# A change to a kernel

A Trainium2 kernel in Tile. Each change is traced through the code before it is run; then its result is given, and at the end why.

## The inputs

The reference program's inputs, by name, type and shape:

~~~text
x: float32 [32, 128, 32, 32]
L0_conv_weight: float32 [128, 128, 3, 3]
L0_conv_bias: float32 [128]
L1_conv_nin_w: float32 [128, 128]
L1_conv_bn1_g: float32 [128]
L1_conv_bn1_b: float32 [128]
L1_conv_bn1_m: float32 [128]
L1_conv_bn1_v: float32 [128]
L1_conv_in_proj_w: float32 [512, 128]
L1_conv_conv_w: float32 [256, 4]
L1_conv_conv_b: float32 [256]
L1_conv_x_proj_w: float32 [40, 256]
L1_conv_dt_proj_w: float32 [256, 8]
L1_conv_dt_proj_b: float32 [256]
L1_conv_A_log: float32 [256, 16]
L1_conv_D: float32 [256]
L1_conv_out_proj_w: float32 [128, 256]
L1_conv_nin2_w: float32 [128, 128]
L1_conv_bn2_g: float32 [128]
L1_conv_bn2_b: float32 [128]
L1_conv_bn2_m: float32 [128]
L1_conv_bn2_v: float32 [128]
L2_conv_conv1_w: float32 [8, 128]
L2_conv_conv1_b: float32 [8]
L2_conv_bn_g: float32 [8]
L2_conv_bn_b: float32 [8]
L2_conv_bn_m: float32 [8]
L2_conv_bn_v: float32 [8]
L2_conv_convh_w: float32 [128, 8]
L2_conv_convh_b: float32 [128]
L2_conv_convw_w: float32 [128, 8]
L2_conv_convw_b: float32 [128]
L2_conv_mlpx_w1: float32 [128, 128]
L2_conv_mlpx_b1: float32 [128]
L2_conv_mlpx_w2: float32 [128, 128]
L2_conv_mlpx_b2: float32 [128]
L2_conv_mlpy_w1: float32 [128, 128]
L2_conv_mlpy_b1: float32 [128]
L2_conv_mlpy_w2: float32 [128, 128]
L2_conv_mlpy_b2: float32 [128]
L2_conv_adjust_w: float32 [128, 256]
L2_conv_mx_in_w: float32 [512, 128]
L2_conv_mx_conv_w: float32 [256, 1, 4]
L2_conv_mx_conv_b: float32 [256]
L2_conv_mx_xproj_w: float32 [40, 256]
L2_conv_mx_dt_w: float32 [256, 8]
L2_conv_mx_dt_b: float32 [256]
L2_conv_mx_Alog: float32 [256, 16]
L2_conv_mx_D: float32 [256]
L2_conv_mx_out_w: float32 [128, 256]
L2_conv_my_in_w: float32 [512, 128]
L2_conv_my_conv_w: float32 [256, 1, 4]
L2_conv_my_conv_b: float32 [256]
L2_conv_my_xproj_w: float32 [40, 256]
L2_conv_my_dt_w: float32 [256, 8]
L2_conv_my_dt_b: float32 [256]
L2_conv_my_Alog: float32 [256, 16]
L2_conv_my_D: float32 [256]
L2_conv_my_out_w: float32 [128, 256]
L3_conv_pre_w: float32 [4, 128]
L3_conv_pre_b: float32 [4]
L3_conv_q_weights: float32 [2, 4, 3]
L3_conv_post_w: float32 [128, 4]
L3_conv_post_b: float32 [128]
~~~

## The kernel

This version passes the check below. Parts that the changes do not touch are left out, as marked.

~~~python
import math
from contextlib import ExitStack
import ml_dtypes
import numpy as np
import concourse.bacc as bacc
import concourse.bass as bass
import concourse.tile as tile
from concourse import mybir
from concourse.bass_utils import run_bass_kernel_spmd
F32 = mybir.dt.float32
BF16 = mybir.dt.bfloat16
AF = mybir.ActivationFunctionType
# ... lines 13 to 15 left out
P = 128
S = 32
HW = S * S
L = S + 3
DS = 16
DTR = 8
NQ = 4
# ... lines 23 to 34 left out
def constants():
    group = np.kron(np.eye(P // 4), np.full((4, 4), 0.25))
    ident = np.eye(P)
    combos = [(1, a, b, c) for a in (1, -1) for b in (1, -1) for c in (1, -1)]
    turns = np.zeros((NQ, 16))
    offset = np.zeros((16, 1))
# ... lines 41 to 44 left out
        offset[t] = 0.25 * (t // 8)
# ... lines 46 to 86 left out
def layout(i):
# ... lines 88 to 90 left out
    out = {
# ... lines 92 to 98 left out
        "nin": np.stack([g("L1_conv_nin_w").T, g("L1_conv_nin2_w").T], axis=1),
        "c1": g("L2_conv_conv1_w").T,
        "chw": np.stack([g("L2_conv_convh_w").T, g("L2_conv_convw_w").T], axis=1),
        "mlp": np.stack(
            [g(f"L2_conv_mlp{a}_w{j}").T for a in "xy" for j in (1, 2)], axis=1
        ),
        "adj": halves(g("L2_conv_adjust_w").T),
# ... lines 106 to 108 left out
        "post": g("L3_conv_post_w").T,
# ... lines 110 to 112 left out
    for name, args, flips in (
        ("m1", [g("L1_conv_" + k) for k in keys1], (False, True)),
        ("mx", [g("L2_conv_mx_" + k) for k in keys2], (False,)),
        ("my", [g("L2_conv_my_" + k) for k in keys2], (False,)),
    ):
        for k, v in mamba_arrays(*args, flips).items():
            out[f"{name}_{k}"] = v
    return {k: np.ascontiguousarray(v) for k, v in out.items()}
def back(ap):
# ... lines 122 to 128 stand in the diff
        return self.pool.tile(shape, dtype, tag=tag, name=name, bufs=self.BUFS.get(tag, 1))
class Mamba:
    def __init__(self, k, pool, name, variants):
        nc, d = k.nc, k.d
        self.zw = pool.tile([P, variants, 2 * P], F32, name=f"{name}_zw")
        self.xw = pool.tile([P, 2, P], F32, name=f"{name}_xw")
        self.dw = pool.tile([P, 2 * P], F32, name=f"{name}_dw")
        self.ow = pool.tile([P, variants, 2, P], F32, name=f"{name}_ow")
        self.pv = pool.tile([P, 2, 3 + DS], F32, name=f"{name}_pv")
        self.wc = pool.tile([P, variants, 4, 2 * P], F32, name=f"{name}_wc")
        self.na = pool.tile([P, 2, DS], F32, name=f"{name}_na")
# ... lines 140 to 146 stand in the diff
            nc.sync.dma_start(cw, d[f"{name}_cw"][:, t].to_broadcast([P, 2 * P]))
            for v in range(variants):
                nc.vector.tensor_tensor(self.wc[:, v, t], uw[:, v], cw, ALU.mult)
        nc.scalar.activation(self.na, self.pv[:, :, 3:], AF.Exp)
        nc.vector.tensor_scalar(self.na, self.na, -1.0, None, ALU.mult)
        for h in range(2):
            nc.vector.tensor_scalar(self.skip[:, h], k.ident, self.vec(2, h), None, ALU.mult)
    def vec(self, which, h):
        return self.pv[:, h, which : which + 1]
class Stage:
    def __init__(self, run, *, pe=0.0, act=0.0, pool=0.0, dve=0.0, takes=False, gap=1, at=0):
# ... lines 158 to 164 stand in the diff
        self.ch = min(512, T)
        self.chunks = [slice(c, c + self.ch) for c in range(0, T, self.ch)]
    def stages(self, at=0):
        k, m, v, T, ch = self.k, self.m, self.v, self.T, self.ch
        nc = k.nc
        n = len(self.chunks)
        blocks = [(h, c) for h in range(2) for c in range(n)]
        def new(tag, dtype=F32, halves=True):
            return k.work.tile([P, 2, T] if halves else [P, T], dtype, tag=tag, name=tag)
        def project(h, c, part):
            def run():
                if (h, c, part) == (0, 0, 0):
                    self.uc = new("uc")
                if part == 0:
                    self.ps = k.mm(ch)
                    k.open += 1
                ps = self.ps
                for j in (2 * part, 2 * part + 1):
                    nc.tensor.matmul(
                        self.view(ps), m.wc[:, v, j, h * P : (h + 1) * P], self.taps(j, c),
                        start=(j == 0), stop=(j == 3),
                    )
# ... lines 187 to 195 stand in the diff
        def small(c):
            def run():
                cs = self.chunks[c]
                ps = k.mm(ch)
                if c == 0:
                    self.dbl = new("dbl", halves=False)
                for h in range(2):
                    nc.tensor.matmul(ps, m.xw[:, h], self.uc[:, h, cs], start=(h == 0), stop=(h == 1))
                k.later(lambda: nc.scalar.copy(self.dbl[:, cs], ps))
            return run
# ... lines 206 to 211 stand in the diff
            self.w = new("sp_w")
            self.rest = self.w[:, 0]
        def split1():
            nc.gpsimd.tensor_tensor(self.rest[64:], self.dbl[64:], self.parts[64:], ALU.subtract)
        def split2():
            nc.gpsimd.tensor_copy(self.parts[64:], self.rest[64:])
        def split3():
            nc.gpsimd.tensor_tensor(self.rest[96:], self.rest[96:], self.parts[96:], ALU.subtract)
        def split4():
            nc.gpsimd.tensor_copy(self.parts[96:], self.rest[96:])
        def rate(h):
            def run():
                if h == 0:
                    self.dt, self.du, self.r = new("dt"), new("du"), new("sp_r")
                for c, cs in enumerate(self.chunks):
                    at = 32 * (2 * h + c)
                    ps = k.mm(ch)
                    nc.tensor.matmul(
                        ps, m.dw[at : at + 32, h * P : (h + 1) * P], self.dbl[at : at + 32, cs],
                        start=True, stop=True,
                    )
                    k.later(parted(h, cs, ps))
            return run
        def parted(h, cs, ps):
            def run():
                nc.scalar.activation(self.du[:, h, cs], ps, AF.Abs, bias=m.vec(1, h))
# ... lines 238 to 245 stand in the diff
                w = self.w[:, h]
                nc.scalar.activation(w, self.du[:, h], AF.Identity, bias=k.one)
                nc.scalar.activation(w, w, AF.Identity, bias=k.less)
            return run
        def total(what, h):
            out, a, b, op = {
                "lost": ("w", "w", "du", ALU.subtract), "rest": ("r", "r", "w", ALU.subtract),
                "dt": ("dt", "dt", "r", ALU.add), "du": ("du", "dt", "uc", ALU.mult),
            }[what]
            def run():
                o, a_, b_ = (getattr(self, t)[:, h] for t in (out, a, b))
                nc.gpsimd.tensor_tensor(o, a_, b_, op)
            return run
        def totals(what):
            return [Stage(total(what, h), pool=2.3) for h in range(2)]
        taken = [
            Stage(project(h, c, part), pe=1.75, act=0.7 + 2.6 * part * c, takes=part == 0, at=at - 14)
            for h, c in blocks for part in range(2)
# ... lines 264 to 275 stand in the diff
        nc = k.nc
        def gate(h, c):
            def run():
                if h == 0 and c == 0:
                    self.sz = k.work.tile([P, 2, T], F32, tag="sz", name="sz")
                cs = self.chunks[c]
                ps = k.mm(self.ch)
                nc.tensor.matmul(
                    self.view(ps), m.zw[:, self.v, h * P : (h + 1) * P], self.here(c),
# ... lines 285 to 291 stand in the diff
        return [
            Stage(gate(h, c), pe=0.9, act=0.6 + 2.6 * c, takes=True)
            for h in range(2) for c in range(len(self.chunks))
        ]
class Plan:
    RATES = (1.3, 1.9, 1.2, 0.6)
    def __init__(self, k):
        self.k, self.streams = k, []
        self.credit = list(self.RATES)
    def add(self, stages, start, end):
        if stages:
            self.streams.append({"left": list(stages), "last": start - 1, "start": start, "end": end})
    def slot(self, i):
        k = self.k
        self.credit = [min(c + r, 2.0 * r) for c, r in zip(self.credit, self.RATES)]
        def slack(s):
            return (s["end"] - i) / len(s["left"])
        for s in sorted((s for s in self.streams if s["start"] <= i), key=slack):
            stage = s["left"][0]
            if i < max(stage.at, s["last"] + stage.gap):
                continue
            if stage.takes and k.open > 1:
# ... lines 314 to 316 left out
            stage.run()
            self.credit = [c_ - c for c, c_ in zip(stage.cost, self.credit)]
            s["last"] = i
            s["left"].pop(0)
        late = [s for s in self.streams if s["left"] and s["end"] < i]
        assert not late, (i, [(s["start"], s["end"], len(s["left"])) for s in late])
        self.streams = [s for s in self.streams if s["left"]]
    def alone(self):
        k, i = self.k, 10**6
        while self.streams:
            for s in list(self.streams):
                if not k.sticky:
                    k.flush()
                s["left"].pop(0).run()
                if not s["left"]:
                    self.streams.remove(s)
            if not k.sticky:
                k.flush()
# ... lines 335 to 343 stand in the diff
        self.steps = steps
        for i in range(3):
            self.load(i)
        self.decay(0)
        self.decay(1)
        self.spread(0)
        self.input(0)
        for i in range(len(steps)):
            self.decay(i + 2)
            if not k.sticky:
                k.flush()
            self.spread(i + 1)
# ... lines 356 to 366 stand in the diff
        if not self.has(i):
            return
        k, (w, h, n) = self.k, self.steps[i]
        self.cc[i] = t = k.work.tile([P, w.T], F32, tag="cc", name="cc")
        k.nc.sync.dma_start(t, w.rows[n : n + 1].to_broadcast([P, w.T]))
    def decay(self, i):
        if not self.has(i):
# ... lines 374 to 379 stand in the diff
    def spread(self, i):
        if not self.has(i):
# ... lines 382 to 391 stand in the diff
        k.nc.vector.tensor_tensor(t, w.du[:, h], t, ALU.mult)
    def scan(self, i):
        k, (w, h, n) = self.k, self.steps[i]
        way = back if w.reverse else (lambda ap: ap)
        self.hh[i] = t = k.work.tile([P, w.T], F32, tag="hh", name="hh")
        k.nc.vector.tensor_tensor_scan(
            way(t), way(self.da.pop(i)), way(self.bu.pop(i)), 0.0, ALU.mult, ALU.add
        )
    def weigh(self, i):
        k, (w, h, n) = self.k, self.steps[i]
        t = self.hh[i]
        k.nc.gpsimd.tensor_tensor(t, t, self.cc.pop(i), ALU.mult)
    def add(self, i):
        if not self.has(i):
            return
        k, (w, h, n) = self.k, self.steps[i]
        nc, m = k.nc, w.m
        t = self.hh.pop(i)
        if n == 0:
            self.y = []
            for c, cs in enumerate(w.chunks):
                y = k.psy.tile([P, w.ch], F32, tag=f"y{c}", name=f"y{c}")
                self.y.append(y)
                nc.tensor.matmul(y, m.skip[:, h], w.uc[:, h, cs], start=True, stop=False)
                if not w.first:
                    nc.tensor.matmul(y, k.ident, self.carry[:, h, cs], start=False, stop=False)
        for y, cs in zip(self.y, w.chunks):
            nc.tensor.matmul(y, k.ident, t[:, cs], start=False, stop=(n == DS - 1))
        if n < DS - 1:
            return
        if not w.last:
            if h == 0:
                self.carry = k.work.tile([P, 2, w.T], F32, tag="carry", name="carry")
# ... lines 425 to 443 stand in the diff
    def flush(self):
        found, self.waiting, self.sticky = self.waiting, [], False
        for read in found:
            read()
    def group_stats(self, xt, pool, mv=None):
        nc = self.nc
        st = pool.tile([P, 2, 6], F32, tag="gn_st", name="gn_st")
        for j in range(2):
            nc.vector.bn_stats(st[:, j], xt[:, j * 512 : (j + 1) * 512])
        ag = pool.tile([P, 2], F32, tag="gn_ag", name="gn_ag")
        nc.vector.bn_aggr(ag, st.rearrange("p a b -> p (a b)"))
        if mv is None:
            mv = pool.tile([P, 2], F32, tag="gn_mv", name="gn_mv")
        ps = self.mm()
# ... lines 458 to 461 left out
        nc.vector.scalar_tensor_tensor(dv, dv, dv, ag[:, 1:2], ALU.mult, ALU.add)
        ps = self.mm()
        nc.tensor.matmul(ps[:, 0:1], self.group, dv, start=True, stop=True)
        nc.scalar.activation(dv, ps[:, 0:1], AF.Sqrt, bias=self.eps)
# ... lines 466 to 473 left out
        nc.scalar.activation(sc, v, AF.Sqrt, bias=self.eps[:rows])
# ... lines 475 to 483 left out
    def stats_stages(self, xt, pool, mv):
        nc = self.nc
        t = {}
        def sums():
            st = pool.tile([P, 2, 6], F32, tag="gn_st", name="gn_st")
# ... lines 489 to 494 left out
            nc.tensor.matmul(t["ps"][:, 0:1], self.group, t["ag"][:, 0:1], start=True, stop=True)
            self.later(spread)
        def spread():
            nc.vector.tensor_copy(mv()[:, 0:1], t["ps"][:, 0:1])
# ... lines 499 to 504 left out
            nc.tensor.matmul(t["ps"][:, 0:1], self.group, t["dv"], start=True, stop=True)
            self.later(deviation)
        def deviation():
            nc.vector.tensor_scalar(t["dv"], t["ps"][:, 0:1], 1e-5, None, ALU.add)
            nc.gpsimd.tensor_tensor(mv()[:, 1:2], t["dv"], self.power, ALU.pow)
        return [
            Stage(sums, dve=1.6), Stage(mean, pe=0.3, takes=True, gap=2),
            Stage(variance, pe=0.3, takes=True, gap=3),
        ]
    def run(self):
        tc, nc, d = self.tc, self.nc, self.d
        with ExitStack() as ctx:
            cst = ctx.enter_context(tc.tile_pool(name="cst", bufs=1))
            self.dram = ctx.enter_context(tc.tile_pool(name="dram", bufs=2, space=bass.MemoryType.DRAM))
            cbig = cst.tile([P, 2 * P], F32, name="cbig")
            nc.sync.dma_start(cbig, d["cbig"])
            self.group, self.ident = cbig[:, :P], cbig[:, P:]
            self.sel = cst.tile([P, DS, P], BF16, name="sel")
            nc.sync.dma_start(self.sel, d["sel"])
            self.vecs = cst.tile([P, len(VEC)], F32, name="vecs")
            nc.scalar.dma_start(self.vecs, d["vec"])
            self.eps = cst.tile([P, 1], F32, name="eps")
            nc.vector.memset(self.eps, 1e-5)
            self.one = cst.tile([P, 1], F32, name="one")
            nc.vector.memset(self.one, 1.0)
            self.less = cst.tile([P, 1], F32, name="less")
# ... lines 531 to 537 stand in the diff
                self.psm = scans.enter_context(tc.tile_pool(name="psm", bufs=2, space=PSUM))
                self.psb = scans.enter_context(tc.tile_pool(name="psb", bufs=2, space=PSUM))
# ... lines 540 to 545 stand in the diff
    def vec(self, name):
        i = VI[name]
        return self.vecs[:, i : i + 1]
    def images(self):
        tc, nc, d = self.tc, self.nc, self.d
        with ExitStack() as ctx:
            par = ctx.enter_context(tc.tile_pool(name="par", bufs=1))
            img = ctx.enter_context(tc.tile_pool(name="img", bufs=2))
# ... lines 554 to 558 left out
            bn = [
                self.fold_bn(par, f"bn{j}", *(self.vec(f"L1_conv_bn{j}_{c}") for c in "gbmv"), P)
# ... lines 561 to 570 left out
            def layer0(im):
                hpad = im.hpad
                def load():
                    im.xt = img.tile([P, HW], F32, tag="xt", name="xt")
# ... lines 575 to 577 left out
                    im.mv = img.tile([P, 2], F32, tag="gn_mv", name="gn_mv")
# ... lines 579 to 587 left out
                def conv(c, row):
                    def run():
                        if row == 0:
                            im.ps = self.mm()
                            self.open += 1
                        for jj in range(3):
                            nc.tensor.matmul(
                                im.ps.rearrange("p (h w) -> p h w", w=S), w0[:, 3 * row + jj],
                                xpad[:, 16 * c + row : 16 * c + row + 16, jj : jj + S],
                                start=(row == 0 and jj == 0), stop=(row == 2 and jj == 2),
                            )
                        if row == 2:
                            self.open -= 1
                            self.later(added(c, im.ps))
# ... lines 602 to 607 left out
                def normal():
                    im.g2 = img.tile([P, HW], F32, tag="tmp", name="g2")
                    normalized(im.g2, im.xt)
                def inner(c):
                    def run():
                        ps = self.mm()
                        nc.tensor.matmul(
                            ps, nin[:, 0], im.g2[:, c * 512 : (c + 1) * 512], start=True, stop=True
                        )
                        self.later(
                            lambda: nc.scalar.activation(
                                hpad[:, 3 + c * 512 : 3 + (c + 1) * 512], ps, AF.Relu,
                                bias=bn[0][1], scale=bn[0][0],
                            )
                        )
                    return run
                stats = self.stats_stages(lambda: im.xt, img, lambda: im.mv)
                return [
                    Stage(load), *stats, Stage(pad, act=1.2, gap=2),
                    *(Stage(conv(c, r), pe=2.6, takes=r == 0) for c in range(2) for r in range(3)),
                    *stats, Stage(normal, act=1.2, gap=2),
                    *(Stage(inner(c), pe=0.9, act=0.8, takes=True) for c in range(2)),
                ]
            def way_out(im, w):
                def run(c):
                    def run():
                        cs = slice(c * 512, (c + 1) * 512)
                        if w.v == 0 and c == 0:
                            im.o = img.tile([P, HW], F32, tag="tmp", name="o")
# ... lines 637 to 643 stand in the diff
                        self.later(
                            lambda: nc.vector.scalar_tensor_tensor(
                                into, ps, 0.25, had, ALU.mult, ALU.add
                            )
                        )
                    return run
                return [Stage(run(c), pe=1.75, dve=0.7, takes=True) for c in range(2)]
            def end(im):
                def inner(c):
                    def run():
                        cs = slice(c * 512, (c + 1) * 512)
                        ps = self.mm()
                        nc.tensor.matmul(ps, nin[:, 1], im.o[:, cs], start=True, stop=True)
                        self.later(
                            lambda: nc.scalar.activation(
                                im.o[:, cs], ps, AF.Relu, bias=bn[1][1], scale=bn[1][0]
                            )
                        )
                    return run
                def total():
                    nc.gpsimd.tensor_tensor(im.xt, im.xt, im.o, ALU.add)
                    nc.sync.dma_start(
                        self.x2[im.idx : im.idx + 1].rearrange("a p l -> p (a l)"), im.xt
                    )
                    im.st = img.tile([P, 2 * L + 2], F32, tag="means", name="st")
                    nc.gpsimd.memset(im.st, 0.0)
                def rows():
                    nc.vector.tensor_reduce(
                        im.st[:, 3:L], im.xt.rearrange("p (h w) -> p h w", w=S), AX.X, ALU.add
                    )
                def columns():
                    nc.vector.tensor_reduce(
                        im.st[:, L + 3 : 2 * L], im.xt.rearrange("p (h w) -> p w h", w=S),
                        AX.X, ALU.add,
                    )
                def means():
                    st, mv = im.st, im.st[:, 2 * L :]
# ... lines 681 to 689 stand in the diff
                    Stage(total, pool=2.4, gap=2), Stage(rows, dve=1.3, gap=2),
                    Stage(columns, dve=1.3), *stats, Stage(means, dve=0.5, gap=2),
                ]
            images, ways, plan = [], [], Plan(self)
            for j in range(self.n):
                im = Image()
                im.idx, im.hpad = j, hpads[j % 2]
                images.append(im)
                for v in range(2):
                    for r in range(2):
                        def taps(t, c, hp=im.hpad, r=r):
                            at = (6 - t if r else t) + c * 512
                            return hp[:, at : at + 512]
                        def here(c, hp=im.hpad):
                            return hp[:, 3 + c * 512 : 3 + (c + 1) * 512]
# ... lines 705 to 730 stand in the diff
                plan.alone()
    def attention(self, right):
        tc, nc, d = self.tc, self.nc, self.d
        T = self.n * S
        ch = min(512, T)
        per = ch // S
        with ExitStack() as ctx:
            par = ctx.enter_context(tc.tile_pool(name="par2", bufs=1))
            ms = [Mamba(self, par, "mx", 1), Mamba(self, par, "my", 1)]
# ... lines 740 to 750 left out
            self.circuit(right, par)
            view = lambda ps: ps.rearrange("p (n l) -> p n l", l=S)
            chunks = [(c, slice(c * ch, (c + 1) * ch)) for c in range(T // ch)]
            biases = [self.vec("L2_conv_convh_b"), self.vec("L2_conv_convw_b")]
            g8s, ways = [], []
            both8 = self.work.tile([8, 2, T], F32, tag="carry", name="g8")
            for a, m in enumerate(ms):
                def taps(t, c, a=a):
# ... lines 759 to 761 left out
                for c, cs in chunks:
                    ps = self.mm(ch)
                    nc.tensor.matmul(view(ps[:8]), c1, taps(3, c), start=True, stop=True)
                    nc.scalar.activation(g8[:, cs], ps[:8], AF.Gelu, bias=sh, scale=sc)
                ways.append(
                    Direction(
                        self, m, 0, taps, lambda c, taps=taps: taps(3, c), view, T, segment=S
                    )
                )
            def maps(a):
                def part(c, cs):
                    def run():
                        ps = self.mm(ch)
                        nc.tensor.matmul(ps, chw[:, a], g8s[a][:, cs], start=True, stop=True)
                        nc.scalar.activation(
                            self.maps[:, c * per : (c + 1) * per, a * S : (a + 1) * S],
                            view(ps), AF.Sigmoid, bias=biases[a],
                        )
                    return run
                return [Stage(part(c, cs), pe=0.9, act=0.7, takes=True) for c, cs in chunks]
            def out(a):
                axis = "xy"[a]
                t = {}
                def gate(c, cs):
                    if c == 0:
                        t[1] = self.work.tile([P, T], F32, tag="dbl", name="t1")
# ... lines 788 to 794 stand in the diff
                        lambda: nc.scalar.activation(t[1][:, cs], ps, AF.Sigmoid, bias=biases[a])
                    )
                def inner(c, cs):
                    if c == 0:
                        t[2] = self.work.tile([P, T], F32, tag="sp_r", name="t2")
                    ps = self.mm(ch)
                    nc.tensor.matmul(ps, mlp[:, 2 * a], t[1][:, cs], start=True, stop=True)
                    self.later(
                        lambda: nc.scalar.activation(
                            t[2][:, cs], ps, AF.Gelu, bias=self.vec(f"L2_conv_mlp{axis}_b1")
                        )
                    )
                def outer(c, cs):
                    ps = self.mm(ch)
                    nc.tensor.matmul(ps, mlp[:, 2 * a + 1], t[2][:, cs], start=True, stop=True)
                    self.later(
                        lambda: nc.scalar.activation(
                            self.maps[:, c * per : (c + 1) * per, (2 + a) * S : (3 + a) * S],
                            view(ps), AF.Identity, bias=self.vec(f"L2_conv_mlp{axis}_b2"),
                        )
                    )
                return [
                    Stage(lambda part=part, c=c, cs=cs: part(c, cs), pe=1.8, act=0.7, takes=True, gap=2 - c)
                    for part in (gate, inner, outer) for c, cs in chunks
                ]
            with tc.manual_schedule():
                each = Steps.SLOTS
                plan = Plan(self)
                ahead = ways[1].stages()
                done = 5 * T // ch
# ... lines 825 to 834 stand in the diff
    def sine(self, pool, name, turns, rows, cols):
        nc = self.nc
        k = pool.tile([rows, cols], F32, name=name)
        nc.vector.tensor_scalar(k, turns, MAGIC, None, ALU.add)
        nc.vector.tensor_scalar(k, k, MAGIC, None, ALU.subtract)
        nc.vector.tensor_tensor(turns, turns, k, ALU.subtract)
        nc.scalar.activation(turns, turns, AF.Sin, scale=TWO_PI)
    def circuit(self, keep, pool):
        nc, d = self.nc, self.d
        small = keep.tile([16, 65], F32, name="csmall")
        nc.sync.dma_start(small, d["csmall"])
        signs, offset, start, ez = small[:NQ, 0:16], small[:, 16:17], small[:, 17:33], small[:NQ, 33:65]
# ... lines 847 to 854 left out
        self.wt = keep.tile([P, 16], F32, name="wt")
        ps = self.mm()
# ... lines 857 to 859 left out
        ps = self.mm()
# ... lines 861 to 863 left out
        ps = self.mm()
# ... lines 865 to 875 left out
        sa, sb, st, ca, cb, ct = (ang[:, i] for i in range(6))
        u = pool.tile([16, 6, g], F32, name="u")
        for at, (x, y, neg) in enumerate(
            ((ca, ct, 1), (sa, ct, 1), (sa, ct, -1), (cb, st, 1), (cb, st, -1), (sb, st, 1))
        ):
# ... lines 881 to 891 left out
        for layer in range(2):
            for w in range(NQ):
# ... lines 894 to 898 left out
                for i in range(2):
                    for part in range(2):
                        dst = split(new, part, i)
                        begun = False
                        for j in range(2):
                            re, im, nim = (t[:, gate : gate + 1] for t in mats[i][j])
# ... lines 905 to 928 left out
    def tail(self):
        tc, nc, d = self.tc, self.nc, self.d
        with ExitStack() as ctx:
            par = ctx.enter_context(tc.tile_pool(name="par3", bufs=1))
            img = ctx.enter_context(tc.tile_pool(name="img3", bufs=3))
# ... lines 934 to 1002 left out
~~~

## The check

Each version is built for the chip and then run in the instruction-level simulator with its race detector on. The run must end, and the outputs must be finite and agree with the reference within bounds. A version can fail by a data race, a semaphore race, a deadlock, NaN or inf, wrong values, a read of memory that it has not written, or a refusal by the build. The simulator fills memory that was never written with NaN and refuses most reads of bytes that still belong to an earlier tile. Tile gives a tile its slot at its first write; tiles of one tag take their slots in the order in which the code first writes them, while other ready work may be reordered; a deadlock over slots is found when the kernel is built. The race detector takes semaphore waits and drains, with what follows from them, as order. Queue order serves between TensorE's matmuls and transposes, except in the row-tile case below; on another engine it does not order a compute instruction's write after an earlier compute instruction's read, whatever the distance. It also counts as data races, when nothing orders them, two engines on one PSUM bank and 32-partition quadrant, reads included; two matmuls from different row tiles of one tiling mode into one bank and quadrant; and two Pool instructions in which different Q7 cores both read or both write the same 16 partitions, the cores being counted from each operand's start partition. A wait on an engine's compute instruction covers its earlier compute instructions. Most reads of SBUF or PSUM bytes last written under another tensor's name are refused, padding included.

## Change 1, to the kernel above

~~~diff
--- before.py
+++ after.py
@@ -122,7 +122,9 @@
     step, count = ap.ap[-1]
     return bass.AP(ap.tensor, ap.offset + step * (count - 1), [*ap.ap[:-1], (-step, count)])
 class Work:
-    BUFS = {"uc": 2, "dt": 2, "du": 2, "parts": 2, "cc": 4, "da": 4, "hh": 3}
+    BUFS = {
+        "uc": 2, "dt": 2, "du": 2, "parts": 2, "cc": 3, "da": 4, "hh": 3, "bt": 2, "but": 2,
+    }
     def __init__(self, pool):
         self.pool = pool
     def tile(self, shape, dtype, tag, name):
@@ -140,7 +142,7 @@
         self.skip = pool.tile([P, 2, P], F32, name=f"{name}_skip")
         for key in ("zw", "xw", "dw", "ow", "pv"):
             nc.scalar.dma_start(getattr(self, key), d[f"{name}_{key}"])
-        uw = k.work.tile([P, variants, 2 * P], F32, name=f"{name}_uw", tag="gated")
+        uw = k.work.tile([P, variants, 2 * P], F32, name=f"{name}_uw", tag="sz")
         nc.sync.dma_start(uw, d[f"{name}_uw"])
         for t in range(4):
             cw = k.work.tile([P, 2 * P], F32, name=f"{name}_cw{t}", tag="cc")
@@ -158,7 +160,9 @@
         self.run, self.cost = run, (pe, act, pool, dve)
         self.takes, self.gap, self.at = takes, gap, at
 class Direction:
-    def __init__(self, k, m, v, taps, here, view, T, *, reverse=False, first=True, last=True, segment=None):
+    def __init__(self, k, m, v, taps, here, view, T, *, reverse=False, first=True, last=True, segment=None,
+                 turned=False):
+        self.turned = turned
         self.k, self.m, self.v, self.T = k, m, v, T
         self.taps, self.here, self.view = taps, here, view
         self.reverse, self.first, self.last, self.segment = reverse, first, last, segment
@@ -187,9 +191,7 @@
                 if part == 1:
                     k.open -= 1
                     k.later(
-                        lambda: nc.scalar.activation(
-                            self.uc[:, h, self.chunks[c]], ps, AF.Silu, bias=m.vec(0, h)
-                        ),
+                        lambda: k.silu(self.uc[:, h, self.chunks[c]], ps, bias=m.vec(0, h)),
                         more=c + 1 < n,
                     )
             return run
@@ -206,6 +208,17 @@
         def keep():
             self.rows = k.dram.tile([DS, T], F32, tag="rows", name="rows")
             nc.sync.dma_start(self.rows, self.dbl[:DS])
+        def turn():
+            ps = k.mm()
+            for b in range(T // P):
+                nc.tensor.matmul(
+                    ps[:, 32 * b : 32 * (b + 1)], self.dbl[32:64, b * P : (b + 1) * P],
+                    k.ident[32:64, 32:64], start=True, stop=True, is_transpose=True,
+                )
+            self.bt = k.work.tile([P, T // P, 32], F32, tag="bt", name="bt")
+            k.later(
+                lambda: nc.scalar.copy(self.bt.rearrange("p b n -> p (b n)"), ps[:, : T // 4])
+            )
         def split0():
             self.parts = new("parts", BF16, halves=False)
             nc.gpsimd.tensor_copy(self.parts, self.dbl)
@@ -238,8 +251,10 @@
                 nc.scalar.activation(self.r[:, h, cs], ps, AF.Relu, bias=m.vec(1, h))
             return run
         def expo():
+            k.exps()
             nc.scalar.activation(self.du, self.du, AF.Exp, scale=-1.0)
         def log():
+            k.exps()
             nc.scalar.activation(self.dt, self.du, AF.Ln, bias=k.one)
         def rounded(h):
             def run():
@@ -264,12 +279,34 @@
         ]
         small_ = [Stage(small(c), pe=1.75, act=0.6, takes=True, gap=1 if c else 3) for c in range(n)]
         return [
-            *taken, *small_, Stage(keep, gap=2), Stage(split0, pool=1.1),
+            *taken, *small_, Stage(keep, gap=2),
+            *([Stage(turn, pe=0.9, act=0.5, takes=True)] if self.turned else []),
+            Stage(split0, pool=1.1),
             Stage(rate(0), pe=1.2, act=2.8, takes=True, at=at + 1),
             Stage(split1, pool=2.3), Stage(rate(1), pe=1.2, act=2.8, takes=True),
             Stage(split2, pool=1.1), Stage(expo, act=1.9, gap=2), Stage(split3, pool=2.3),
             Stage(split4, pool=1.1), *(Stage(rounded(h), act=2.2) for h in range(2)),
-            *totals("lost"), Stage(log, act=4.5), *totals("rest"), *totals("dt"), *totals("du"),
+            *totals("lost"), Stage(log, act=1.9), *totals("rest"), *totals("dt"), *totals("du"),
+        ]
+    def turns(self):
+        k = self.k
+        nc, B = k.nc, self.T // P
+        def turn(h, g):
+            def run():
+                if (h, g) == (0, 0):
+                    self.dut = k.work.tile([P, 2, B, P], F32, tag="dut", name="dut")
+                ps = k.mm()
+                for b in range(4):
+                    at = (4 * g + b) * P
+                    nc.tensor.matmul(
+                        ps[:, b * P : (b + 1) * P], self.du[:, h, at : at + P], k.ident,
+                        start=True, stop=True, is_transpose=True,
+                    )
+                into = self.dut[:, h, 4 * g : 4 * g + 4].rearrange("p b d -> p (b d)")
+                k.later(lambda: nc.scalar.copy(into, ps))
+            return run
+        return [
+            Stage(turn(h, g), pe=0.5, act=0.6, takes=True) for h in range(2) for g in range(B // 4)
         ]
     def gates(self):
         k, m, T = self.k, self.m, self.T
@@ -285,7 +322,7 @@
                     start=True, stop=True,
                 )
                 k.later(
-                    lambda: nc.scalar.activation(self.sz[:, h, cs], ps, AF.Silu),
+                    lambda: k.silu(self.sz[:, h, cs], ps),
                     more=c + 1 < len(self.chunks),
                 )
             return run
@@ -335,9 +372,10 @@
         k.flush()
 class Steps:
     SLOTS = 2 * DS
+    TURNED = range(7, 2 * DS, 3)
     def __init__(self, k):
         self.k = k
-        self.cc, self.da, self.hh, self.bu = {}, {}, {}, {}
+        self.cc, self.da, self.hh, self.bu, self.but = {}, {}, {}, {}, {}
     def run(self, ways, plan):
         k = self.k
         steps = [(w, h, n) for w in ways for h in range(2) for n in range(DS)]
@@ -356,11 +394,14 @@
             self.scan(i)
             self.input(i + 1)
             plan.slot(i)
+            self.scale(i + 3)
             self.weigh(i)
             self.add(i - 1)
             self.load(i + 3)
         self.add(len(steps) - 1)
         k.flush()
+    def turned(self, i):
+        return self.steps[i][0].turned and i % self.SLOTS in self.TURNED
     def has(self, i):
         return 0 <= i < len(self.steps)
     def load(self, i):
@@ -374,6 +415,7 @@
             return
         k, (w, h, n) = self.k, self.steps[i]
         self.da[i] = t = k.work.tile([P, w.T], F32, tag="da", name="da")
+        k.exps()
         k.nc.scalar.activation(t, w.dt[:, h], AF.Exp, scale=w.m.na[:, h, n : n + 1])
         if w.segment:
             k.nc.gpsimd.memset(t[:, 0 :: w.segment], 0.0)
@@ -382,10 +424,25 @@
             return
         k, (w, h, n) = self.k, self.steps[i]
         self.bu[i] = t = k.psb.tile([P, w.T], F32, tag="bu", name="bu")
+        if self.turned(i):
+            but = self.but.pop(i)
+            for b in range(w.T // P):
+                k.nc.tensor.matmul(
+                    t[:, b * P : (b + 1) * P], but[:, b], k.ident,
+                    start=True, stop=True, is_transpose=True,
+                )
+            return
         for cs in w.chunks:
             k.nc.tensor.matmul(t[:, cs], k.sel[:, n], w.parts[:, cs], start=True, stop=True)
+    def scale(self, i):
+        if not self.has(i) or not self.turned(i):
+            return
+        k, (w, h, n) = self.k, self.steps[i]
+        self.but[i] = t = k.work.tile([P, w.T // P, P], F32, tag="but", name="but")
+        for b in range(w.T // P):
+            k.nc.scalar.activation(t[:, b], w.dut[:, h, b], AF.Copy, scale=w.bt[:, b, n : n + 1])
     def input(self, i):
-        if not self.has(i):
+        if not self.has(i) or self.turned(i):
             return
         k, (w, h, n) = self.k, self.steps[i]
         t = self.bu[i]
@@ -425,19 +482,25 @@
             for y, cs in zip(self.y, w.chunks):
                 nc.scalar.copy(self.carry[:, h, cs], y)
         else:
-            if h == 0:
-                w.gated = k.work.tile([P, 2, w.T], F32, tag="gated", name="gated")
             for y, cs in zip(self.y, w.chunks):
-                nc.vector.tensor_tensor(w.gated[:, h, cs], y, w.sz[:, h, cs], ALU.mult)
+                nc.vector.tensor_tensor(w.sz[:, h, cs], y, w.sz[:, h, cs], ALU.mult)
 class Kernel:
     def __init__(self, tc, d, out):
         self.tc, self.nc, self.d, self.out = tc, tc.nc, d, out
         self.n = out.shape[0]
         self.waiting, self.open, self.sticky = [], 0, False
+        self.plain = False
     def mm(self, cols=512):
         if len(self.waiting) + self.open > 1:
             self.flush()
         return self.psm.tile([P, cols], F32, tag="mm", name="mm")
+    def silu(self, *args, **kw):
+        self.nc.scalar.activation(*args, AF.Silu, **kw)
+        self.plain = False
+    def exps(self):
+        if not self.plain:
+            self.nc.scalar.preload_act_table_set("natural_log_exp_and_others")
+        self.plain = True
     def later(self, read, more=False):
         self.waiting.append(read)
         self.sticky = more
@@ -531,7 +594,7 @@
             nc.vector.memset(self.less, -1.0)
             self.power = cst.tile([P, 1], F32, name="power")
             nc.vector.memset(self.power, -0.5)
-            self.means = cst.tile([P, self.n, 2 * L + 2], F32, name="means")
+            self.stats = self.dram.tile([P, self.n, 2 * L + 2], F32, name="stats", bufs=1)
             self.x2 = self.dram.tile([self.n, P, HW], F32, name="x2", bufs=1)
             with ExitStack() as scans:
                 self.work = Work(scans.enter_context(tc.tile_pool(name="work", bufs=1)))
@@ -540,6 +603,8 @@
                 self.psy = scans.enter_context(tc.tile_pool(name="psy", bufs=1, space=PSUM))
                 self.images()
                 right = ctx.enter_context(tc.tile_pool(name="maps", bufs=1, side="right"))
+                self.means = right.tile([P, self.n, 2 * L + 2], F32, name="means")
+                nc.sync.dma_start(self.means, self.stats)
                 self.maps = right.tile([P, self.n, 4 * S], F32, name="maps")
                 self.attention(right)
             self.tail()
@@ -637,7 +702,7 @@
                         ps = self.mm()
                         for h in range(2):
                             nc.tensor.matmul(
-                                ps, m.ow[:, w.v, h], w.gated[:, h, cs], start=(h == 0), stop=(h == 1)
+                                ps, m.ow[:, w.v, h], w.sz[:, h, cs], start=(h == 0), stop=(h == 1)
                             )
                         into = im.o[:, cs]
                         had = into if w.v else im.hpad[:, 3 + c * 512 : 3 + (c + 1) * 512]
@@ -681,9 +746,7 @@
                     both = st[:, : 2 * L].rearrange("p (a l) -> p a l", a=2)[:, :, 3:]
                     nc.vector.tensor_scalar(both, both, 1.0 / S, mv[:, 0:1], ALU.mult, ALU.subtract)
                     nc.vector.tensor_scalar(both, both, mv[:, 1:2], None, ALU.mult)
-                    nc.vector.tensor_copy(
-                        self.means[:, im.idx : im.idx + 1].rearrange("p a b -> p (a b)"), st
-                    )
+                    nc.sync.dma_start(self.stats[:, im.idx], st)
                 stats = self.stats_stages(lambda: im.xt, img, lambda: im.st[:, 2 * L :])
                 return [
                     *(Stage(inner(c), pe=0.9, act=0.8, takes=True, gap=2 - c) for c in range(2)),
@@ -705,26 +768,28 @@
                         ways.append(
                             Direction(
                                 self, m, v, taps, here, lambda ps: ps, HW,
-                                reverse=bool(r), first=r == 0, last=r == 1,
+                                reverse=bool(r), first=r == 0, last=r == 1, turned=True,
                             )
                         )
             with tc.manual_schedule():
-                plan.add(layer0(images[0]) + ways[0].stages() + ways[1].stages()[:12], 0, 0)
+                plan.add(layer0(images[0]) + ways[0].stages() + ways[1].stages()[:11], 0, 0)
                 plan.alone()
                 each = Steps.SLOTS
                 for k, w in enumerate(ways):
                     j, q = divmod(k, 4)
                     at = k * each
+                    plan.add(w.turns(), max(at - 3, 0), at + 3)
                     if w.last:
-                        plan.add(w.gates(), at - 12, at + 14)
+                        plan.add(w.gates(), at - 11, at + 14)
                     if q == 2:
-                        plan.add(way_out(images[j], ways[k - 1]), at + 2, at + 20)
+                        plan.add(way_out(images[j], ways[k - 1]), at + 2, at + 14)
                     if q == 0 and j:
-                        plan.add(way_out(images[j - 1], ways[k - 1]) + end(images[j - 1]), at + 2, at + 28)
+                        plan.add(way_out(images[j - 1], ways[k - 1]), at + 2, at + 14)
+                        plan.add(end(images[j - 1]), at + 16, at + 34)
                     if q == 1 and j + 1 < self.n:
                         plan.add(layer0(images[j + 1]), at + 2, at + 48)
                     if k + 1 < len(ways):
-                        done = 0 if k else 12
+                        done = 0 if k else 11
                         plan.add(ways[k + 1].stages(at)[done:], at - 14, at + each - 5)
                 Steps(self).run(ways, plan)
                 plan.add(way_out(images[-1], ways[-1]) + end(images[-1]), 0, 0)
@@ -788,7 +853,7 @@
                     ps = self.mm(ch)
                     for h in range(2):
                         nc.tensor.matmul(
-                            ps, ms[a].ow[:, 0, h], ways[a].gated[:, h, cs], start=(h == 0), stop=False
+                            ps, ms[a].ow[:, 0, h], ways[a].sz[:, h, cs], start=(h == 0), stop=False
                         )
                     nc.tensor.matmul(ps, chw[:, a], g8s[a][:, cs], start=False, stop=True)
                     self.later(
@@ -825,10 +890,12 @@
                 plan.add(ways[0].stages() + ahead[:done], 0, 0)
                 plan.alone()
                 for a, w in enumerate(ways):
-                    plan.add(w.gates(), a * each + 1, a * each + 14)
+                    plan.add(w.gates(), a * (each + 8) + 1, a * each + 14)
                     plan.add(maps(a), a * each + 4, a * each + 28)
                 plan.add(ahead[done:], 1, each - 4)
-                plan.add(out(0), each + 2, 2 * each - 2)
+                way_out = out(0)
+                plan.add(way_out[: len(chunks)], each + 2, each + 7)
+                plan.add(way_out[len(chunks) :], each + 9, 2 * each - 2)
                 Steps(self).run(ways, plan)
                 plan.add(out(1), 0, 0)
                 plan.alone()
~~~

### Trace

1. Hunks in order.
 - `BUFS`: `cc` 4→3; new tags `bt` 2, `but` 2.
 - `Mamba`: `uw` moves from tag `gated` to `sz`.
 - `Direction`: flag `turned`.
 - `project`, `gate`: Silu through `k.silu`, which clears `k.plain`.
 - `turn`: 8 transposes of `dbl[32:64]` into an `mm` bank, copied to `bt` [128, 8, 32].
 - `expo`, `log`, `decay`: `k.exps()` preloads a table set.
 - `turns`: transposes of `du` into `dut` [128, 2, 8, 128], tag `dut`, one slot.
 - `Steps`: `TURNED = range(7, 32, 3)`; `scale(i + 3)` writes `but`; `spread` transposes `but` into `bu`; `input` skips turned steps.
 - `add`: gating in place in `sz`; tag `gated` disappears.
 - `means` becomes DRAM `stats`, reloaded on the right side.
 - Stage counts and plan windows.

2. Silu and the table preload. `exps` preloads only when `plain` is false; `silu` sets it false. Other functions (Relu, Abs, Identity, Copy, Gelu, Sigmoid) do not clear `plain`. The Trainium skill says the compiler back end puts a load before every activation that needs one, so a stale `plain` costs time, not values. Does Sigmoid or Gelu in attention leave Exp under a wrong set? The same insertion covers it. The set name is one the skill lists, holding exp and ln.

3. `turn` operands, T = 1024. Each transpose has input `dbl[32:64, 128 columns]`, identity `k.ident[32:64, 32:64]`, output [128, 32] at columns 32b. Start partitions agree at 32, K = 32, M = 128. Output columns reach 256, and the copy takes `ps[:, : T // 4]` = 256 columns into `bt` 8·32 = 256. All are fp32, so a transpose keeps the dtype. `ident` rows and columns 32..63 form an identity block.

4. Row tiles: these transposes sit on row tile 32 with K = 32, and `rate` matmuls use `at = 32 * (2 * h + c)`, row tiles 0, 32, 64, 96. Can two from different row tiles meet in one bank? Each `k.mm()` draws a slot of `psm` (2 bufs, [P,512] fp32 = one bank). A reused slot waits on the release of its earlier tile, whose reader on ScalarE has waited for its matmul. The 8 transposes of one `turn` share row tile 32. Other banks hold other tiles. Closed by one row tile per `mm` tile, one tile per bank, and the wait at slot reuse.

5. Which rows are B? `rows` takes `dbl[:DS]` for `cc`, so C is rows 0..15. `sel` over `parts` rows gives B via bf16 pieces: `split1` works on `[64:]` and `split3` on `[96:]`, so 32.., 64.. and 96.. plausibly hold pieces of the same projection: copies whose residuals are split. `rate` reads `dbl[at : at + 32]` for at = 0, 32, 64, 96, so each 32-row group also carries the 8 dt rows. Group rows 32..47 would then be B in full fp32 and 64.., 96.. repeats for bf16 residues, if rows 0..15 are C. `scale` uses `w.bt[:, b, n : n + 1]`, n in 0..15: B_n at row 32 + n. The weight layout and `sel` fill are left out. `parts[32:64]` stays the plain bf16 head, with remainders in 64 and 96, which matches B at group 1 onward.

6. `du` at `turns`. Final stage `total("du")` writes `du = dt * uc` on `du[:, h]`. `turns` of way k is planned at `max(at - 3, 0)`; the stages of way k end at `at + each_prev - 5`: `plan.add(ways[k + 1].stages(at)[done:], at - 14, at + each - 5)`, so for k+1 with at' = at + 32, the end is at' − 5. The assertion `s["end"] < i` in `slot` leaves no unfinished stream at i = at' − 4. Turns begin at at' − 3, after `du`. For way 0, `plan.alone()` emits `ways[0].stages()` wholly before.

7. `turns` end `at + 3`, 4 stages, gap 1: `last = start - 1`, runs at at−3, at−2, ... until at+3. First `scale` of a turned step: local 7 is scaled at loop i = at + 4 (`scale(i + 3)`). The last stage runs at i ≤ at + 3 or the assert fires. Does its copy flush by then? `k.flush()` at the head of trip at+4 runs `if not k.sticky`. If the last pending is sticky (gate c = 0 or project c = 0), the copy stays unflushed through that flush. Is this possible? `turn` copy appended at `later(..., more=False)`, then a later `later(..., more=True)` makes the whole list sticky; the copy would remain in `waiting`. `scale(at + 7)` at trip at+4 reads `dut[:, 0, b]` for all b of h = 0, since local 7 is h = 0. The h = 0 groups are the first two turns stages, the last two are h = 1.

8. Continue: the h = 0 stages are stages 1 and 2 of four. With end at+3 and slack ordering, stage 2 would run at latest at+1 (one per slot at gap 1), so its copy has trips at+2, at+3, at+4 and later `mm` calls to be flushed: `if len(self.waiting) + self.open > 1: self.flush()`. Stage 4 calls `mm`; between 2 and 4 the waiting copies exceed one and flush. h = 1 turned steps (local 16, 19, ...) scale much later. The closing line is that `mm` flush.

9. Could `way 0` turns fit? Start 0, `last = -1`, four slots among 0..3: exactly four trips, deadline end 3, assertion at i > 3 with `end < i`: evaluated at i = 4. Stages run at 0,1,2,3 or, since the check at i = 3 asks `3 < 3`, false, up to i = 3 only: at i = 4 the loop can still run before `late` is computed, because stages run first. So five slots 0..4 serve, four needed. At i = 4 `plan.slot(4)` precedes `scale(7)`, in `run`. Pressure on way 0: `layer0` of other images starts later; `ways[1].stages(0)` starts at −14 with 11 done and `gap`; slack of turns (3 − i)/4 is smallest, so it goes first. The `takes` test `k.open > 1`, and credit: pe 0.5, act 0.6 against rate 1.3 and 1.9; fine.

10. `stages[:11]` against 12: `taken` is 2·2·2 = 8 and `small_` is 2, `keep` is the 11th, `turn` the 12th, `split0` the 13th. Before: 12 ended at `split0`; now 11 stops after `keep`. Way 1's `turn` then runs in slots with `at + 1` for `rate(0)`. `dbl` has one slot, `uc` 2, `parts` 2. `dbl` of way 1 is written in `alone` after way 0's readers, all emitted earlier since their stages stand in one list. The `rows` DRAM pool has bufs 2. `bt` bufs 2: way k and k + 1 live together; way k+2's `turn` first write comes when? `taken` has `at=at - 14` and `keep` runs before `rate(0)` at at+1. Way k+1's stages get `at = k*each` and window from at − 14. Its `project` can therefore run at at − 14, and `turn` about at − 14 + 8 + ... = about at − 2. At that point `bt` of k − 1 (slots at−32..at−1) is still read by scales up to local step 31 = 28, scaled at local i 25 = at − 7. 28 is in `range(7, 32, 3)`: 7,10,...,28,31; 31 too: scaled at local 28 = at − 4.

11. Earliest `turn` of k+1: eight projects at gap 1 from at−14 run to at−7, `small(0)` with gap 3 at at−4, `small(1)` at−3, `keep` gap 2 at−1, `turn` at at. The last reader of `bt` k−1 is issued at trip at−4, so the write follows it. No slot cycle.

12. `dut` one slot: way k first writes at at−3; the prior way's last `scale` (local 31) is issued at trip at−4 in `self.scale(i + 3)`. At trip at−3 `plan.slot` runs after. The new copy, on ScalarE, comes after the old scales in the same queue; so slot wait is satisfied. This closes exactly.

13. `but` bufs 2: `scale(i+3)` at trip i, `spread(i+1)` pops at trip i+2 for step i+3. Turned steps are 3 apart within a way, and 31→39 across ways, so at most one or two live. `spread(0)` and `decay` prologue: step 0 and 1 not turned; 7 is scaled at trip 4. Is any turned step missed? No: 7 ≥ 3.

14. `spread` for a turned step: input `but[:, b]` [t 128, d 128] transposed to [d, t] in `bu[:, b*128...]`. `dut[:, h, b]` holds partition t, free d; `bt[:, b, n]` per t. Result is du[d,t]·B_n[t], the quantity `input` formed. `scan` reads `bu` from PSUM, with `da` SBUF: one PSUM input, legal. The old `input` wrote `t` as DVE in PSUM, or elsewhere? It wrote `tensor_tensor(t, w.du, t)` with `t = self.bu[i]` in PSUM, the same place. `bu` [P,1024] is two banks; each 128-column block lies inside one bank, since 512 = 4·128.

15. PSUM count: `psm` 2, `psb` 2·2 = 4, `psy` 2: eight. `k.mm()` default 512 columns is unchanged. Is transpose output fp32 with `is_transpose` from fp32 allowed? Input and output dtype agree, as the skill demands. `start=True` in a shared bank clears bits, not data; nothing accumulates in those banks.

16. `sz` in place: `add` multiplies `y` by `sz` into `sz`. Only last ways have `gates`, and `way_out` reads `ways[k - 1].sz` where `w` of q = 2 gives q = 1 (last). Single-slot `sz`: next gates begin `at - 11`, for a last way at q = 1 or 3; `way_out` of the earlier last way (at' = at − 64) runs at' + 34..46 = at−30..at−18 and is forced done by at−18. Next gate at at−11. Gate first write after all reads. First allocation `uw` under `sz` in the `Mamba` build is read before. `sz` is read by `add` of the last way: h = 0 local 15 added at trip at+16; gate end at+14, flush follows. Four gates over at−11..at+14.

17. Attention: way 0 gates 1..14; way 1 `a * (each + 8) + 1` = 41, end `1 * 32 + 14` = 46. T = n·32; `out(0)` gate part, first `len(chunks)` stages in 34..39, reads `sz` of way 0. Gating of way 0's h = 1 occurs in `add(31)` at trip 32. Stage from 34. Way 1's gates at 41 after 39. Way 1's `add` for h = 0, local 15 at trip 48, gates done by 46. With n = 8..16 images: `chunks` 1 or 2; gates = 2·chunks ≤ 4, window 41..47. `out` gate `gap=2 - c`: start 34, last 33, gap 2 → 35, then 36. Fits. Second part from 41: fine; `t[1]` uses tag `dbl`, written in the gate part at 35 while `ahead` (way 1 stages) must be finished by 28. `turned` is False here, so `ident` and `dut` are unused; `Steps.turned` tests the flag.

18. `done = 5 * T // ch` = 5 chunks: taken 4n plus small n. Unchanged since `turn` is inserted only when turned.

19. `stats` in DRAM: [P, n, 66+...] with `im.st` [P, 2L+2] = 72 columns; `self.stats[:, im.idx]` is [P, 72]. Every image writes its block in `end`, and the load into `means` reads all. Padding columns 0..2 of each half are zeroed by `memset(im.st, 0.0)`, and columns 2L.. hold `mv`. DMA after `means` ops; Tile orders the DRAM read. `im.st` has tag `means` in `img`, now read by a DMA; release waits on it. Pool `dram` tile `stats` has its own tag. `self.means` at right is allocated after `images` returns, and `maps` follows; `tail` runs while `right` (in `ctx`) is open.

20. `end(im)` now starts at+16..at+34, separated from `way_out` at at+2..at+14. `end` reads `im.o`, written by way_out, done by at+14 with flush. At local 16 the copy is long flushed. `im.o` tag `tmp` in `img` bufs 2: layer0 of image j+1 allocates `g2` tag `tmp` and window is q = 1: at+2..at+48; `end` runs in q = 0 of the next image up to +34, where at q=1 begins +32+2. Does `g2` of j+1 come before `end` of j−1 finishes? Order of first writes: o(j−1) long before. `g2`(j+1) takes a free slot of tag `tmp`: g2(j) is dead by then. Before o(j) at image j q=2, o(j−1) is dead too: its readers end by at+34 of q=0, before +66. Closed.

21. `xt` of image j+1 (bufs 2) versus j−1: `load` of j+1 in q=1 at +34, `end` of j−1 must be read out by +34. `end` has about eleven stages; deadline trip 34. `load` can be issued at trip 34 before the final `end` stage that reads `xt`, yet only `means` (which reads `st`, `mv`) is last, and `columns` and `sums` read `xt` earlier by three gaps or more. `Stage(load)` starting before such a read would have a slot wait on a later instruction. The final chain columns → sums → mean(2) → variance(3) → means(2) puts the `xt` reads at least 6 trips earlier. So it closes. `gn_mv` and `means` tags likewise have two slots.

22. `end` capacity: inner gap 2, inner 1, total 2, rows 2, columns 1, sums 1, mean 2, variance 3, means 2: from last = 15 the sum is 16, finishing at 31; deadline 34 (effectively 35). Three or four trips of slack against credit. Removing twelve `input` calls lightens no plan rate; rates are fixed at `RATES`. Other streams then: next way's stages (32 slots, window at−14..at+27, 29-plus stages), turns, and gates at q=0 none. The builder assert could fail, but `slack` sorts by urgency. The `log` cost fell to 1.9, equal to ACT rate, and way 1's `split0` must now run in slots.

23. Stage chain of way k+1: after `turn` at at: split0 +1, rate(0) at +2, split1, rate(1), split2, expo gap 2, split3, split4, rounded×2, lost×2, log, rest×2, dt×2, du×2: 20 gaps from `turn` gives about at+20, deadline at+27. GPSIMD credit 1.2 per trip, cap 2.4; pool cost 1.1·3 + 2.3·10 = 26.3 over 27 trips at 1.2 = 32.4, plus `total` 2.4 and `pow` uses. In a q=0 way: 28.7 of 32.4. The admission rule is left out (lines 314 to 316), so the exact fit cannot be computed.

24. Space: `gated` (8 KiB) leaves, `cc` loses 4 KiB, `means` leaves `cst` during images; `dut` adds 8 KiB, `but` 2·4 = 8, `bt` 2·1 = 2 KiB. Net +18 −12 = +6 KiB in `work`, less n·288 bytes of `means`. The base total cannot be formed from printed lines.

25. `cc` with 3 slots: `load(i+3)` is issued after `weigh(i)` popped cc(i). Live are i+1, i+2, i+3: three. The prologue loads 0, 1, 2. In `Mamba`, the `cw` tiles also rotate through `cc`, read by DVE promptly. Closed by the order `weigh` then `load`.

26. Weighing: ScalarE copy scale reads `bt` [P,1] as a pointer scale with `AF.Copy`; is a tensor scale allowed with Copy? The skill says ids of Copy get their own operand handling in the back end; it does not say a pointer scale is refused, and an ACTIVATE takes scale as a per-partition pointer. No bias is passed. No semaphore is hand-written, so nothing there to race. The riskiest new access is single-slot `dut`, closed by trip at−4 for local 31 against `max(at - 3, 0)`. Residual doubt is the space total and the plan assert in steps 22 to 24. The windows appear sized to these limits, so the forecast is a pass.

Verdict before the run: it passes the check (chance of passing: 75 in 100).

### Result

The version passed the check. It also gave the right result on a Trainium2 chip.

## Why change 1 passed

A near version deadlocked:

~~~text
DeadlockException: Deadlock detected!
Tile sz_91869 (needed by I-91900, InstActivation from kernel.py::498) is waiting for a slot of tag 'sz' (without tag= or offset=, a tile's tag is its name) of pool 'work' (bufs=1); all of that tag's slots are held by sz_91345.
Tile mm_91909 (needed by I-91910, InstMatmult from kernel.py::855) is waiting for a slot of tag 'mm' (without tag= or offset=, a tile's tag is its name) of pool 'psm' (bufs=2); all of that tag's slots are held by mm_91870, mm_91890.
[cut]
~~~

From that version to this one:

~~~diff
--- before.py
+++ after.py
@@ -891,8 +891,10 @@
                 plan.alone()
                 for a, w in enumerate(ways):
-                    plan.add(w.gates(), a * each + 1, a * each + 14)
+                    plan.add(w.gates(), a * (each + 8) + 1, a * each + 14)
                     plan.add(maps(a), a * each + 4, a * each + 28)
                 plan.add(ahead[done:], 1, each - 4)
-                plan.add(out(0), each + 2, 2 * each - 2)
+                way_out = out(0)
+                plan.add(way_out[: len(chunks)], each + 2, each + 7)
+                plan.add(way_out[len(chunks) :], each + 9, 2 * each - 2)
                 Steps(self).run(ways, plan)
                 plan.add(out(1), 0, 0)
~~~

The weak point is the single slot of tag `sz` in attention. Gating now writes in place and `out(0)` reads `ways[a].sz`, so way 0's tile must live until its projection matmuls have run. Way 1's gates need a new `sz` tile.

The near version added way 1's gates from trip `a * each + 1` = 33, but `out(0)` only from `each + 2` = 34; its first stage, with gap 2 after last = 33, could run no earlier than 35. The first way-1 Silu could thus precede the last reader of way 0's tile. The message shows this: `sz_91869` waits while `sz_91345` holds the only slot, and `mm_91909` finds both `psm` slots held by `mm_91870` and `mm_91890`. The blocked matmul, at `kernel.py::855`, is by the hunk header the projection in `out` that would free the `sz` slot. The two held `mm` tiles are likely gate results whose evacuation waits for `sz`; the message names no source for them.

Here `way_out[: len(chunks)]` has end 39; the assertion lets its stages run no later than slot 40, and way 1's gates start at 41. The deciding rule, from the stated Tile behaviour and the message, is that a slot frees only after its old tile's readers. The kernel before the change read `gated` there; the last reader of `sz` was `add(31)`, at trip 32.

The trace in hindsight. The forecast was right. Step 17 decided it: way 0's reads precede gates at 41.

False words:
- 7: "runs at i ≤ at + 3"; the assertion permits at + 4.
- 8: "at latest at+1"; at + 2.
- 16: "forced done by at−18"; at − 17.
- 17: "n = 8..16 images: `chunks` 1 or 2"; `x` has 32 images, so T is 1024 and `chunks` 2. "finished by 28"; 29. "gates done by 46"; 47. "`ident` and `dut` are unused"; `add` still multiplies by `k.ident`.
- 20: "done by at+14"; at + 15, so "long flushed" is too strong.
- 21: "about eleven stages"; nine.
- 22: "32 slots"; −14 to 27 is 42. "twelve `input` calls"; nine per way. "gates at q=0 none"; the gates of the q = 1 way open at at+21, inside the q = 0 way.

Step 5 rested on left-out weight layout, step 20 on an unproven `tmp` order, step 23 on left-out admission lines. The pass settles the space total, plan assertions and the pointer scale on `AF.Copy` for the tested build; the chip run also gave the right result.

To carry over. When a product is stored in place in a single-slot tile and `tc.manual_schedule` fixes the order, move every later read of it ahead of the next tile's first write, or give the tag a second slot. Check the latest slot the deadline assertion permits against the next writer's earliest slot.
